# Earlier start of the second attention's first Q/K projection, inside the last chunk of the first expert layer: tensor, scalar, gpsimd and DMA-queue schedules

A Trainium2 kernel in raw Bass, reviewed for correctness before it was run.

## The reference

~~~python
import numpy as np
import jax
import jax.numpy as jnp
def _softmax(x, axis=-1):
    return jax.nn.softmax(x, axis=axis)
def _gelu(x):
    return jax.nn.gelu(x, approximate=True)
def _silu(x):
    return jax.nn.silu(x)
def _sigmoid(x):
    return jax.nn.sigmoid(x)
def _layernorm(x, axis=-1, eps=1e-05):
    m = jnp.mean(x, axis=axis, keepdims=True)
    v = jnp.var(x, axis=axis, keepdims=True)
    return (x - m) / jnp.sqrt(v + eps)
def _scatter_add(tgt, idx, src, axis=0):
    return tgt.at[idx].add(src)
def _segment_sum(src, seg, n):
    return jax.ops.segment_sum(src, seg, n)
kernel_name = 'mk_hybrid_d1_jaxref_r8_488964'
def setup_inputs(seed: int=0):
    np.random.seed(seed)
    _w = jnp.asarray
    def _L0_attn_a_setup():
        import jax, jax.numpy as jnp
        import numpy as np
        EPS = 1e-05
        NUM_HEADS = 16
        def _linear_attention(x, Wq, Wk, Wv, Wo, bo):
            B, L, E = x.shape
            H = NUM_HEADS
            D = E // H
            q = (x @ Wq.T).reshape(B, L, H, D)
            k = (x @ Wk.T).reshape(B, L, H, D)
            v = (x @ Wv.T).reshape(B, L, H, D)
            phi_q = jax.nn.elu(q) + 1.0
            phi_k = jax.nn.elu(k) + 1.0
            pq = jnp.moveaxis(phi_q, 1, 0)
            pk = jnp.moveaxis(phi_k, 1, 0)
            vt = jnp.moveaxis(v, 1, 0)
            S0 = jnp.zeros((B, H, D, D), x.dtype)
            z0 = jnp.zeros((B, H, D), x.dtype)
            def step(carry, inp):
                S, z = carry
                pq_t, pk_t, v_t = inp
                S = S + pk_t[..., :, None] * v_t[..., None, :]
                z = z + pk_t
                num = jnp.einsum('bhd,bhde->bhe', pq_t, S)
                den = jnp.sum(pq_t * z, axis=-1, keepdims=True) + EPS
                return ((S, z), num / den)
            (_, _), out = jax.lax.scan(step, (S0, z0), (pq, pk, vt))
            out = jnp.moveaxis(out, 0, 1).reshape(B, L, E)
            return out @ Wo.T + bo
        key = jax.random.key(seed)
        ks = jax.random.split(key, 6)
        B, L, E = (4, 512, 128)
        s = 1.0 / np.sqrt(E)
        return {'x': jax.random.normal(ks[0], (B, L, E), jnp.float32), 'Wq': jax.random.normal(ks[1], (E, E), jnp.float32) * s, 'Wk': jax.random.normal(ks[2], (E, E), jnp.float32) * s, 'Wv': jax.random.normal(ks[3], (E, E), jnp.float32) * s, 'Wo': jax.random.normal(ks[4], (E, E), jnp.float32) * s, 'bo': jnp.zeros((E,), jnp.float32)}
    _L0_attn_a_in = _L0_attn_a_setup()
    def _L0_attn_b_setup():
        import jax, jax.numpy as jnp
        import numpy as np
        B, N, D_MODEL, H = (4, 256, 128, 16)
        key = jax.random.key(seed)
        k1, k2, k3 = jax.random.split(key, 3)
        x = jax.random.normal(k1, (B, N, D_MODEL), dtype=jnp.float32)
        Wqkv = jax.random.normal(k2, (3 * D_MODEL, D_MODEL), dtype=jnp.float32) * 0.02
        bqkv = jnp.zeros((3 * D_MODEL,), dtype=jnp.float32)
        Wo = jax.random.normal(k3, (D_MODEL, D_MODEL), dtype=jnp.float32) * 0.02
        bo = jnp.zeros((D_MODEL,), dtype=jnp.float32)
        return {'x': x, 'Wqkv': Wqkv, 'bqkv': bqkv, 'Wo': Wo, 'bo': bo}
    _L0_attn_b_in = _L0_attn_b_setup()
    def _L0_ffn_setup():
        import jax, jax.numpy as jnp
        import numpy as np
        B, S, D = (1, 256, 128)
        E, F = (16, 128)
        NG, TKG, K = (4, 2, 4)
        NSH = 2
        SCALE = 2.5
        STD = 0.02
        EPG = E // NG
        def _route(x_flat, router_w, bias):
            logits = x_flat.astype(jnp.float32) @ router_w.T
            scores = jax.nn.sigmoid(logits)
            s = scores + bias[None, :]
            sg = s.reshape(-1, NG, EPG)
            group_score = jax.lax.top_k(sg, 2)[0].sum(-1)
            gidx = jax.lax.top_k(group_score, TKG)[1]
            gmask = jnp.sum(jax.nn.one_hot(gidx, NG, dtype=jnp.float32), axis=1) > 0
            emask = jnp.repeat(gmask, EPG, axis=1)
            masked = jnp.where(emask, s, -1.0)
            topk_idx = jax.lax.top_k(masked, K)[1]
            tw = jnp.take_along_axis(scores, topk_idx, axis=1)
            tw = tw / (tw.sum(-1, keepdims=True) + 1e-20)
            tw = tw * SCALE
            return (topk_idx, tw)
        key = jax.random.key(seed)
        ks = jax.random.split(key, 8)
        return {'hidden_states': jax.random.normal(ks[0], (B, S, D), jnp.float32), 'router_w': jax.random.normal(ks[1], (E, D), jnp.float32) * STD, 'bias': jnp.zeros((E,), jnp.float32), 'gate_w': jax.random.normal(ks[2], (E, D, F), jnp.float32) * STD, 'up_w': jax.random.normal(ks[3], (E, D, F), jnp.float32) * STD, 'down_w': jax.random.normal(ks[4], (E, F, D), jnp.float32) * STD, 'sh_gate_w': jax.random.normal(ks[5], (D, NSH * F), jnp.float32) * STD, 'sh_up_w': jax.random.normal(ks[6], (D, NSH * F), jnp.float32) * STD, 'sh_down_w': jax.random.normal(ks[7], (NSH * F, D), jnp.float32) * STD}
    _L0_ffn_in = _L0_ffn_setup()
    _d = {'L0_attn_a_x': _L0_attn_a_in['x'], 'L0_attn_a_Wq': _L0_attn_a_in['Wq'], 'L0_attn_a_Wk': _L0_attn_a_in['Wk'], 'L0_attn_a_Wv': _L0_attn_a_in['Wv'], 'L0_attn_a_Wo': _L0_attn_a_in['Wo'], 'L0_attn_a_bo': _L0_attn_a_in['bo'], 'L0_attn_b_Wqkv': _L0_attn_b_in['Wqkv'], 'L0_attn_b_bqkv': _L0_attn_b_in['bqkv'], 'L0_attn_b_Wo': _L0_attn_b_in['Wo'], 'L0_attn_b_bo': _L0_attn_b_in['bo'], 'L0_ffn_router_w': _L0_ffn_in['router_w'], 'L0_ffn_bias': _L0_ffn_in['bias'], 'L0_ffn_gate_w': _L0_ffn_in['gate_w'], 'L0_ffn_up_w': _L0_ffn_in['up_w'], 'L0_ffn_down_w': _L0_ffn_in['down_w'], 'L0_ffn_sh_gate_w': _L0_ffn_in['sh_gate_w'], 'L0_ffn_sh_up_w': _L0_ffn_in['sh_up_w'], 'L0_ffn_sh_down_w': _L0_ffn_in['sh_down_w']}
    _x0 = _d['L0_attn_a_x']
    _d['L0_attn_a_x'] = jax.random.normal(jax.random.fold_in(jax.random.key(seed), 1), (8, 256, 128), dtype=_x0.dtype)
    del _x0
    return _d
def reference(L0_attn_a_x, L0_attn_a_Wq, L0_attn_a_Wk, L0_attn_a_Wv, L0_attn_a_Wo, L0_attn_a_bo, L0_attn_b_Wqkv, L0_attn_b_bqkv, L0_attn_b_Wo, L0_attn_b_bo, L0_ffn_router_w, L0_ffn_bias, L0_ffn_gate_w, L0_ffn_up_w, L0_ffn_down_w, L0_ffn_sh_gate_w, L0_ffn_sh_up_w, L0_ffn_sh_down_w):
    def _L0_attn_a_ref(x, Wq, Wk, Wv, Wo, bo):
        import jax, jax.numpy as jnp
        import numpy as np
        EPS = 1e-05
        NUM_HEADS = 16
        def _linear_attention(x, Wq, Wk, Wv, Wo, bo):
            B, L, E = x.shape
            H = NUM_HEADS
            D = E // H
            q = (x @ Wq.T).reshape(B, L, H, D)
            k = (x @ Wk.T).reshape(B, L, H, D)
            v = (x @ Wv.T).reshape(B, L, H, D)
            phi_q = jax.nn.elu(q) + 1.0
            phi_k = jax.nn.elu(k) + 1.0
            pq = jnp.moveaxis(phi_q, 1, 0)
            pk = jnp.moveaxis(phi_k, 1, 0)
            vt = jnp.moveaxis(v, 1, 0)
            S0 = jnp.zeros((B, H, D, D), x.dtype)
            z0 = jnp.zeros((B, H, D), x.dtype)
            def step(carry, inp):
                S, z = carry
                pq_t, pk_t, v_t = inp
                S = S + pk_t[..., :, None] * v_t[..., None, :]
                z = z + pk_t
                num = jnp.einsum('bhd,bhde->bhe', pq_t, S)
                den = jnp.sum(pq_t * z, axis=-1, keepdims=True) + EPS
                return ((S, z), num / den)
            (_, _), out = jax.lax.scan(step, (S0, z0), (pq, pk, vt))
            out = jnp.moveaxis(out, 0, 1).reshape(B, L, E)
            return out @ Wo.T + bo
        return _linear_attention(x, Wq, Wk, Wv, Wo, bo)
    def _L0_attn_b_ref(x, Wqkv, bqkv, Wo, bo):
        import jax, jax.numpy as jnp
        import numpy as np
        B, N, D_MODEL, H = (4, 256, 128, 16)
        b, n, _ = x.shape
        qkv = x @ Wqkv.T + bqkv
        qkv = qkv.reshape(b, n, H, -1).transpose(0, 2, 1, 3)
        q, k, v = jnp.split(qkv, 3, axis=-1)
        scale = k.shape[-1] ** 0.5
        scores = jnp.einsum('bhqd,bhkd->bhqk', q, k) / scale
        attn = jax.nn.softmax(scores, axis=-1)
        out = jnp.einsum('bhqk,bhkd->bhqd', attn, v)
        out = out.transpose(0, 2, 1, 3).reshape(b, n, -1)
        return out @ Wo.T + bo
    def _L0_ffn_ref(hidden_states, router_w, bias, gate_w, up_w, down_w, sh_gate_w, sh_up_w, sh_down_w):
        import jax, jax.numpy as jnp
        import numpy as np
        B, S, D = (1, 256, 128)
        E, F = (16, 128)
        NG, TKG, K = (4, 2, 4)
        NSH = 2
        SCALE = 2.5
        STD = 0.02
        EPG = E // NG
        def _route(x_flat, router_w, bias):
            logits = x_flat.astype(jnp.float32) @ router_w.T
            scores = jax.nn.sigmoid(logits)
            s = scores + bias[None, :]
            sg = s.reshape(-1, NG, EPG)
            group_score = jax.lax.top_k(sg, 2)[0].sum(-1)
            gidx = jax.lax.top_k(group_score, TKG)[1]
            gmask = jnp.sum(jax.nn.one_hot(gidx, NG, dtype=jnp.float32), axis=1) > 0
            emask = jnp.repeat(gmask, EPG, axis=1)
            masked = jnp.where(emask, s, -1.0)
            topk_idx = jax.lax.top_k(masked, K)[1]
            tw = jnp.take_along_axis(scores, topk_idx, axis=1)
            tw = tw / (tw.sum(-1, keepdims=True) + 1e-20)
            tw = tw * SCALE
            return (topk_idx, tw)
        x = hidden_states.reshape(-1, D)
        topk_idx, tw = _route(x, router_w, bias)
        combine = (jax.nn.one_hot(topk_idx, E, dtype=tw.dtype) * tw[..., None]).sum(1)
        h = jnp.einsum('td,edf->etf', x, gate_w)
        u = jnp.einsum('td,edf->etf', x, up_w)
        y = jnp.einsum('etf,efd->etd', jax.nn.silu(h) * u, down_w)
        routed = jnp.einsum('etd,te->td', y, combine)
        sh = jax.nn.silu(x @ sh_gate_w) * (x @ sh_up_w) @ sh_down_w
        return (routed + sh).reshape(hidden_states.shape)
    x = L0_attn_a_x
    x = x + _L0_attn_a_ref(_layernorm(x, axis=-1), L0_attn_a_Wq, L0_attn_a_Wk, L0_attn_a_Wv, L0_attn_a_Wo, L0_attn_a_bo)
    x = x + _L0_ffn_ref(_layernorm(x, axis=-1), L0_ffn_router_w, L0_ffn_bias, L0_ffn_gate_w, L0_ffn_up_w, L0_ffn_down_w, L0_ffn_sh_gate_w, L0_ffn_sh_up_w, L0_ffn_sh_down_w)
    x = x + _L0_attn_b_ref(_layernorm(x, axis=-1), L0_attn_b_Wqkv, L0_attn_b_bqkv, L0_attn_b_Wo, L0_attn_b_bo)
    x = x + _L0_ffn_ref(_layernorm(x, axis=-1), L0_ffn_router_w, L0_ffn_bias, L0_ffn_gate_w, L0_ffn_up_w, L0_ffn_down_w, L0_ffn_sh_gate_w, L0_ffn_sh_up_w, L0_ffn_sh_down_w)
    return x
_drawn_inputs = setup_inputs
def setup_inputs(seed=0):
    import zlib
    import numpy as np
    out = dict(_drawn_inputs(seed))
    spreads = {'L0_attn_a_bo': (0.0, 0.1),
     'L0_attn_b_bqkv': (0.0, 0.434),
     'L0_attn_b_bo': (0.0, 0.1),
     'L0_ffn_bias': (0.0, 0.558)}
    factors = {'L0_attn_b_Wqkv': 7.571,
     'L0_ffn_router_w': 6.006,
     'L0_ffn_gate_w': 4.028,
     'L0_ffn_up_w': 3.983,
     'L0_ffn_down_w': 4.014,
     'L0_ffn_sh_gate_w': 3.547,
     'L0_ffn_sh_up_w': 3.482,
     'L0_ffn_sh_down_w': 3.498}
    for name, (base, spread) in spreads.items():
        noise = np.random.default_rng([zlib.crc32(name.encode()), seed]).standard_normal(out[name].shape)
        drawn = base * np.exp(spread * noise) if base else spread * noise
        out[name] = jnp.asarray(drawn.astype(out[name].dtype))
    for name, factor in factors.items():
        out[name] = (out[name] * factor).astype(out[name].dtype)
    return out
~~~

## The kernel before

This version passed the check below.

Parts that the change does not touch are left out, as marked.

~~~python
import concourse.bass as bass
from concourse import mybir
from contextlib import ExitStack
CBUFS = 4
class NormSems:
    def __init__(self, sem, prefix, shifted):
        if shifted:
            self.nb = sem(prefix + "nb")
        self.st = sem(prefix + "st")
        self.mv = sem(prefix + "mv")
        self.ve = sem(prefix + "ve")
        self.rs = sem(prefix + "rs")
        self.xn = sem(prefix + "xn")
        self.xt = sem(prefix + "xt")
        self.xs = sem(prefix + "xs")
        self.xl = sem(prefix + "xl")
class AttentionSems:
    def __init__(self, sem, prefix, k, rows_read):
        self.lo = sem(prefix + "lo")
        self.qw = sem(prefix + "qw")
        self.qr = rows_read
        self.xv = sem(prefix + "xv")
# ... lines 23 to 72 left out
def hybrid_block(nc, ins, out):
    f32 = mybir.dt.float32
    f32r = mybir.dt.float32r
    ALU = mybir.AluOpType
    ACT = mybir.ActivationFunctionType
    AX = mybir.AxisListType
    (x_in, wq_a, wk_a, wv_a, wo_a, bo_a, wqkv_b, bqkv_b, wo_b, bo_b,
     router_w, router_bias, gate_w, up_w, down_w, sh_gate, sh_up, sh_down) = ins
    P = 128
    BATCH, SEQ, DM = x_in.shape
    TOKENS = BATCH * SEQ
    TILES = TOKENS // P
    CT = 4
    CHUNK = CT * P
    CHUNKS = TILES // CT
    H = 16
    HD = DM // H
    HG = 4
    BPC = CHUNK // SEQ
    SLOTS = HG * BPC
    EXPERTS = router_w.shape[0]
    SHARED = 2
    UNITS = EXPERTS + SHARED
    GROUPS, TOP_GROUPS, TOP_K = 4, 2, 4
    EPG = EXPERTS // GROUPS
    ROUTE_SCALE = 2.5
    LN_EPS = 1e-5
    DEN_EPS = 1e-5
    SOFTMAX_SCALE = float(HD) ** -0.5
    BIG = 3e38
    PIECES, UPP = 6, 3
# ... lines 104 to 106 left out
    with ctx:
        def sb(name, shape, dt=f32):
            return ctx.enter_context(nc.sbuf_tensor(name, shape, dt))
        def sem(name):
            return ctx.enter_context(nc.semaphore(name))
        X = sb("X", [P, TILES, DM])
        XH = sb("XH", [P, TOKENS], f32r)
        XL = sb("XL", [P, TOKENS], f32r)
        CB = sb("CB", [EXPERTS, TOKENS])
        PQ = sb("PQ", [P, CHUNK])
        CS = sb("CS", [P, CBUFS, CHUNK])
        WH = sb("WH", [P, UNITS, 3, P], f32r)
        WL = sb("WL", [P, UNITS, 3, P], f32r)
        stage = sb("stage", [P, 2, UPP, 3, P])
        QS = sb("QS", [P, HG, CHUNK], f32r)
        KS = sb("KS", [P, HG, CHUNK], f32r)
        Q2 = sb("Q2", [P, 2, SEQ], f32r)
        PT = sb("PT", [P, 2, 4, CHUNK])
        V = sb("V", [P, 2, CT, H, 32])
        PHI = sb("PHI", [P, 2, CHUNK])
        HP = sb("HP", [P, 2, CHUNK], f32r)
        OTS = sb("OTS", [P, CHUNK])
        OTOK = sb("OTOK", [P, CT, DM])
        OTT = sb("OTT", [P, CHUNK])
        XN = sb("XN", [P, CT, DM])
        XS = sb("XS", [P, CHUNK])
        XV = sb("XV", [P, CHUNK])
        MEXP = sb("MEXP", [P, 2, 2, P])
        MASK = sb("MASK", [P, P])
        nat = stage[:, 0, :, :, :].rearrange("p a b c -> p (a b) c")
        QKR = [OTT[:, 0:DM], XS[:, 0:DM]]
        QKH = sb("QKH", [P, 2, DM], f32r)
        QKL = sb("QKL", [P, 2, DM], f32r)
        WQH = sb("WQH", [P, 2, DM], f32r)
        WQL = sb("WQL", [P, 2, DM], f32r)
        WV = sb("WV", [P, 2, DM])
        WO = sb("WO", [P, 2, DM])
        RT = sb("RT", [P, EXPERTS])
        BO = sb("BO", [P, 2, DM])
        BV = sb("BV", [P, H, HD])
        RB = sb("RB", [P, EXPERTS])
        BROW = OTS[0:1, 0:3 * DM]
        SROW = CB[0:1, 0:2 * DM].rearrange("p (w x) -> p w x", w=2)
        BIAS = sb("BIAS", [P, 2])
        EIGHTH = sb("EIGHTH", [P, 1])
        HEADS = sb("HEADS", [P, HG])
        ident = sb("ident", [P, P])
        STT_ = sb("LNST", [P, CT, 6])
        MV = sb("MV", [P, CT, 2])
        VE = sb("VE", [P, CT])
        RS = sb("RS", [P, CT])
        RM = sb("RM", [P, CT])
        NB = sb("NB", [P, CT])
        NEG = sb("NEG", [P, CT])
# ... lines 161 to 164 left out
        NH = sb("NH", [P, CT])
        EPS = sb("EPS", [P, CT])
        ONE = sb("ONE", [P, 1])
# ... lines 168 to 170 left out
        SUMS = sb("SUMS", [P, 4])
        SUM_EPS = sb("SUM_EPS", [P, 1])
        RDEN = sb("RDEN", [P, CT, 4])
        TH64 = sb("TH64", [P, TILES, EXPERTS])
        SC = sb("SC", [P, CT, EXPERTS])
        SB8 = sb("SB8", [P, CT * GROUPS, 8])
        TOP = sb("TOP", [P, CT * GROUPS, 8])
        HALF = sb("HALF", [P, 1])
        RSCALE = sb("RSCALE", [P, CT])
        pool_junk = sb("pool_junk", [P, 1])
        T1 = sb("T1", [P, CT * GROUPS])
        GE = sb("GE", [P, CT, GROUPS + 8 - TOP_GROUPS])
        GM = sb("GM", [P, CT, 8])
        GR = sb("GR", [P, CT, GROUPS + 8 - TOP_GROUPS])
        GMK = sb("GMK", [P, CT, GROUPS])
        T4 = sb("T4", [P, CT, EXPERTS])
        ME = sb("ME", [P, CT, EXPERTS + 8 - TOP_K])
        EM = sb("EM", [P, CT, 8])
        ER = sb("ER", [P, CT, EXPERTS + 8 - TOP_K])
        W = sb("W", [P, CT, EXPERTS])
        SM = sb("SM", [P, CT])
        SME = sb("SME", [P, CT])
        RSM = sb("RSM", [P, CT])
        C = sb("C", [P, CT, EXPERTS])
        combine = nc.dram_tensor("combine_rows", [2, EXPERTS, TOKENS], f32).ap()
        spread = nc.dram_tensor("head_rows", [2, 2, H, 4, HD, CHUNK], f32).ap()
        READ_A = 2 * 16 * (CHUNKS - 1)
        TH = PT[:, 0, 0:2, :]
        AB = PT[:, 0, 2:4, :]
        GG = PT[:, 1, 0:3, :]
        KX = CS
        PK = HP[:, 0, :].bitcast(f32)
        GH = QS[:, 1:4, :]
        GL = KS[:, 1:4, :]
        S4 = ctx.enter_context(nc.psum_tensor("bank0123", [P, 4, 512], f32))
        BANK = [S4[:, i, :] for i in range(4)]
        BANK += [ctx.enter_context(nc.psum_tensor(f"bank{i}", [P, 512], f32)) for i in range(4, 8)]
        S = BANK[0:4]
        OT, PJ, MT, TP = BANK[4:8]
        G = [BANK[0], BANK[1], BANK[4]]
        U = [BANK[2], BANK[3], BANK[5]]
        BLOCKS = RDEN
        TP0 = [OT, TP, TP, TP]
        Y = BANK[6]
# ... lines 215 to 237 left out
        LN = [NormSems(sem, f"ln{k}_", k != 2) for k in range(4)]
        s_rows_read = [sem(f"head_rows{j}_loaded") for j in range(4)]
        AT = [AttentionSems(sem, f"at{k}_", k, s_rows_read) for k in range(2)]
        s_row_buffer = [sem(f"combine_row{i}_loaded") for i in range(CBUFS)]
        FF = [ExpertSems(sem, f"ff{k}_", s_row_buffer) for k in range(2)]
# ... lines 243 to 259 left out
        LAST_PAIR = 0
        ITEMS = SLOTS * CHUNKS
        PAIRS = ITEMS // 2
        PIECE_SLOTS = [9, 9, 10, 12, 12, 13, 15, 15, 17, 17, 19, 19, 23, 23, 24, 25, 25, 30]
        POOL_ROUTE_SLOTS = [{24: (0,), 26: (2,), 28: (3,), 30: (5,), 32: (7,)},
                            {27: (0,), 28: (2,), 29: (3,), 31: (5,), 32: (7,)}]
        DVE_ROUTE_SLOTS = [{25: (1,), 26: (8,), 27: (2, 3), 29: (4, 5), 31: (6,)},
# ... lines 267 to 272 left out
        LINKS = 18
        WEIGHTS_SLOT = [34, 34]
        ROUTER_SLOT = [22, 26]
        def router_bank(k, c):
            return TP if k or c == CHUNKS - 1 else MT
        FIRST_SLOT = [0, 2]
        PROJECTION_SLOT = {2: 0, 4: 1}
        FEATURE_SLOT = {0: (0, 0)}
        for c, n in ((1, 4), (2, 12), (3, 19)):
            FEATURE_SLOT[n], FEATURE_SLOT[n + 1] = (0, c), (1, c)
        UNIT_SLOT = [36, 37]
        LATE_SLOTS = [{1: (36,), 2: (37,), 3: (38, 39), 4: (40,), 5: (41,), 6: (42,), 7: (43,), 9: (44,), 10: (45,),
# ... lines 285 to 287 left out
        LATE_UNITS = {2: (0, 1), 3: (2,), 4: (3, 4, 5), 5: (6, 7, 8, 9), 6: (10, 11, 12), 7: (13, 14), 10: (15, 16), 11: (17,)}
        POOL_ROUTE_AT = {False: {4: (0,), 7: (2,), 9: (3,), 11: (5,), 13: (7,)},
                         True: {0: (0,), 2: (2,), 4: (3,), 6: (5,), 8: (7,)}}
        DVE_ROUTE_AT = {False: {6: (1,), 7: (8,), 8: (2,), 9: (3,), 10: (4,), 11: (5,), 12: (6,)},
                        True: {1: (1, 8), 3: (2, 3), 5: (4, 5), 7: (6,)}}
        WEIGHTS_UNIT = {False: 14, True: 10}
        STATS_AT = {9: (0, 1), 10: (2, 3)}
        APPLY_AT = {13: (0, 1), 14: (2, 3)}
        def layers(eng, slot, unit):
            for k in range(2):
                for n in range(FIRST_SLOT[k], UNIT_SLOT[k]):
                    if k == 1:
                        for u in LATE_UNITS.get(n, ()):
                            unit(0, CHUNKS, u, False, True, False)
                    slot(k, n)
                for u in range(UNITS):
                    for n in LATE_SLOTS[k].get(u, ()):
                        slot(k, n)
                    unit(k, 0, u, True, False, True)
                with eng.Fori(1, CHUNKS - 1) as c:
                    for u in range(UNITS):
                        unit(k, c, u, True, True, True)
                for u in range(UNITS):
                    unit(k, CHUNKS - 1, u, True, True, False)
            for u in range(12):
                unit(1, CHUNKS, u, False, True, False)
        block = ctx.enter_context(nc.Block())
        @block.sync
        def _(sp):
# ... lines 317 to 334 left out
            def constant_rows():
                sp.wait_ge(s_cr, 1)
                for r in range(2):
                    for w, t in enumerate((QS, KS)):
                        sp.dma_start(spread[w, r, :, 3, :, :], t[:, 0, :].bitcast(f32)).then_inc(AT[0].qw, 16)
            def write_rows(A, c, w, low):
                for part in (2 - w,) if low else (0, 1 + w):
                    sp.dma_start(spread[w, c % 2, :, part, :, :], PHI[:, w, :] if low else HP[:, w, :].bitcast(f32))\
                      .then_inc(A.qw, 16)
            def first_rows(c):
                A = AT[0]
                for w in range(2):
                    sp.wait_ge(A.hi, 2 * (c - 1) + w + 1)
                    write_rows(A, c, w, False)
                    sp.wait_ge(A.lo, 2 * (c - 1) + w + 1)
                    write_rows(A, c, w, True)
                sp.wait_ge(A.qw, 16 * (4 + 6 * c))
                for j in range(HG):
                    if c > 1:
                        sp.wait_ge(A.s1, 4 * (SLOTS * (c - 1) + 2 * j + 2))
                    for w, t in enumerate((QS, KS)):
                        sp.dma_start(t[:, j, :].bitcast(f32),
                                     spread[w, c % 2, HG * j:HG * (j + 1)].rearrange("h s c t -> (h s c) t"))\
                          .then_inc(A.qr[j], 16)
            def spread_rows(c):
                A = AT[1]
                for w in range(2):
                    sp.wait_ge(A.px, 2 * c + w + 1)
                    write_rows(A, c, w, False)
                    sp.wait_ge(A.lo, 2 * c + w + 1)
                    write_rows(A, c, w, True)
                sp.wait_ge(A.qw, 16 * 6 * (c + 1))
                for j in range(HG):
                    if c:
                        sp.wait_ge(A.s2[LAST_PAIR], 2 * (SLOTS * (c - 1) + 2 * j + 2))
                    elif j:
                        sp.wait_ge(FF[0].d, UNITS * CHUNKS - 3 + j)
                    for w, t in enumerate((QS, KS)):
                        sp.dma_start(t[:, j, :].bitcast(f32),
                                     spread[w, c % 2, HG * j:HG * (j + 1)].rearrange("h s c t -> (h s c) t"))\
                          .then_inc(A.qr[j], 16)
            def store(c):
                sp.wait_ge(FF[1].res, c + 1)
                sp.dma_start(out_tiles[:, bass.ds(c * CT, CT), :], X[:, bass.ds(c * CT, CT), :]).then_inc(s_out, 16)
            def rows(k, c):
                A, F = AT[k], FF[k]
                sp.wait_ge(A.cb, c + 1)
                sp.dma_start(combine[k, :, c * CHUNK:(c + 1) * CHUNK], CB[:, c * CHUNK:(c + 1) * CHUNK]).then_inc(F.cr, 16)
                sp.wait_ge(F.cr, 16 * (c + 1))
                for e in range(EXPERTS):
                    n = c * EXPERTS + e
                    if n >= CBUFS:
                        sp.wait_ge(F.b, n - CBUFS + 1)
                    elif k == 1:
                        sp.wait_ge(FF[0].b, EXPERTS * CHUNKS)
                    else:
                        sp.wait_ge(A.s1, 4 * ITEMS)
                    sp.dma_start(CS[:, n % CBUFS, :], combine[k, e, c * CHUNK:(c + 1) * CHUNK].partition_broadcast(P))\
                      .then_inc(F.cl[n % CBUFS], 16)
                    if k == 1 and c and e == EXPERTS // 2:
                        store(c - 1)
            piece(0)
            piece(1)
            constant_rows()
            for c in range(1, CHUNKS):
                first_rows(c)
                if c < CHUNKS - 1:
                    piece(2 * c)
                    piece(2 * c + 1)
            for c in range(CHUNKS):
                rows(0, c)
            for c in range(CHUNKS):
                spread_rows(c)
            for c in range(CHUNKS):
                rows(1, c)
            store(CHUNKS - 1)
            sp.wait_ge(s_out, 16 * CHUNKS)
        @block.gpsimd
        def _(pool):
            pool.memset(ident[:, :], 0.0).then_inc(s_id, 1)
            pool.wait_ge(s_id, 1)
            pool.affine_select(out=ident[:, :], in_=ident[:, :], compare_op=ALU.not_equal, fill=1.0, base=0,
                               pattern=[[-1, P]], channel_multiplier=1).then_inc(s_id, 1)
            pool.memset(NH[:, :], -0.5)
            pool.memset(EPS[:, :], LN_EPS)
            pool.memset(ONE[:, :], 1.0)
            pool.memset(NEG[:, :], -1.0).then_inc(s_pc, 1)
# ... lines 422 to 428 left out
            pool.affine_select(out=BLOCKS[:, :, :], in_=BLOCKS[:, :, :], compare_op=ALU.is_ge, fill=0.0, base=0,
                               pattern=[[-HD, HG], [-32, 4]], channel_multiplier=1).then_inc(s_pc, 1)
            pool.wait_ge(s_pc, 3)
            pool.affine_select(out=BLOCKS[:, :, :], in_=BLOCKS[:, :, :], compare_op=ALU.is_ge, fill=0.0, base=HD - 1,
                               pattern=[[HD, HG], [32, 4]], channel_multiplier=-1).then_inc(s_pc, 1)
            def first_power(c):
                pool.wait_ge(LN[0].mv, c + 1)
# ... lines 436 to 534 left out
            def value_rows(k, c):
                A = AT[k]
# ... lines 537 to 539 left out
                pool.tensor_tensor(XV[:, :], ch(XH, c, CHUNK).bitcast(f32), ch(XL, c, CHUNK).bitcast(f32),
                                   ALU.add).then_inc(A.xv, 1)
            def rows_low(c, w):
                pool.wait_ge(AT[1].px, 2 * c + w + 1)
                pool.tensor_tensor(PHI[:, w, :].bitcast(f32r), PHI[:, w, :], HP[:, w, :].bitcast(f32),
                                   ALU.subtract).then_inc(AT[1].lo, 1)
            def first_low(w, c):
                pool.wait_ge(AT[0].ph, 2 * c + w + 1)
# ... lines 548 to 550 left out
                pool.tensor_tensor(PHI[:, w, :].bitcast(f32r), PHI[:, w, :], HP[:, w, :].bitcast(f32),
                                   ALU.subtract).then_inc(AT[0].lo, 1)
            def qk_low():
                pool.wait_ge(s_qkh, 1)
# ... lines 555 to 563 left out
            def slot(k, n):
                A, L, Lnext = AT[k], LN[2 * k], LN[2 * k + 1]
                c, g = n // SLOTS, n % SLOTS
                cur = 0 <= n < ITEMS
                def head_keys(j):
                    if n == 2:
# ... lines 570 to 573 left out
                if k == 0:
                    if 2 <= n < 1 + HG:
                        head_keys(n - 1)
                    if n in NORM0_POWER:
# ... lines 578 to 589 left out
                    for q, at in enumerate(PIECE_SLOTS):
                        if at == n:
                            pool.wait_ge(s_wh, q + 1)
                            pool.tensor_tensor(three_of(WL[:, q, :, :]), three_of(stage[:, q // UPP % 2, q % UPP, :, :]),
                                               three_of(WH[:, q, :, :]).bitcast(f32), ALU.subtract).then_inc(s_wl, 1)
                    if cur and g == 0:
                        value_rows(0, c)
                    if n >= 5 and n - 1 in FEATURE_SLOT:
                        first_low(*FEATURE_SLOT[n - 1])
                else:
                    if g - 1 in PROJECTION_SLOT and c + 1 < CHUNKS:
                        rows_low(c + 1, PROJECTION_SLOT[g - 1])
                    if g == 3 and c + 1 < CHUNKS:
                        value_rows(1, c + 1)
                if cur and g == 6:
                    if k == 0 and c == 0:
                        pool.wait_ge(s_bc, 16 * 4)
# ... lines 607 to 610 left out
                if n >= 21 and g == 5 and c - 2 < CHUNKS:
                    pool.wait_ge(Lnext.xs, c - 1)
                    pool.tensor_tensor(ch(XL, c - 2, CHUNK), XS[:, :], ch(XH, c - 2, CHUNK).bitcast(f32),
                                       ALU.subtract).then_inc(Lnext.xl, 1)
                for part in POOL_ROUTE_SLOTS[k].get(n, ()):
                    route(A, 0, part)
            def unit(k, c, u, cur, prev, more):
                F = FF[k]
                n = c * UNITS + u
                if cur if u >= 1 else prev:
                    pool.wait_ge(F.gh, n)
                    if u >= 4 or prev:
                        pool.wait_ge(F.d, n - 3)
                    pool.tensor_tensor(GL[:, (u - 1) % 3, :], GG[:, (u - 1) % 3, :],
                                       GH[:, (u - 1) % 3, :].bitcast(f32), ALU.subtract).then_inc(F.gl, 1)
                if prev and u == 12 and k == 0:
                    norm_pool(LN[2], c - 1)
                if k == 0 and prev and not cur and u in APPLY_AT:
                    pool.wait_ge(LN[2].rs, c)
                    pool.wait_ge(LN[2].xt, c - 1)
                    for t in APPLY_AT[u]:
                        i = pool.tensor_scalar(XN[:, t, :], X[:, (c - 1) * CT + t, :], MV[:, t, 0:1], RS[:, t:t + 1],
                                               ALU.subtract, ALU.mult)
                    i.then_inc(LN[2].xn, 1)
                if k == 0 and cur and prev and not more:
                    if u == 6:
                        value_rows(1, 0)
                    if u in (8, 10):
                        rows_low(0, u // 2 - 4)
                if prev and u == 17 and k == 0:
                    pool.wait_ge(LN[2].xs, c)
                    pool.tensor_tensor(ch(XL, c - 1, CHUNK), XS[:, :], ch(XH, c - 1, CHUNK).bitcast(f32),
                                       ALU.subtract).then_inc(LN[2].xl, 1)
                if more:
                    for part in POOL_ROUTE_AT[prev].get(u, ()):
                        route(AT[k], c + 1, part)
            layers(pool, slot, unit)
        @block.scalar
        def _(act):
            for m in range(3):
                act.dma_start(nat[:, 4 + m, :], wqkv_b[m * P:(m + 1) * P, :]).then_inc(s_natb, 16)
            act.dma_start(nat[:, 7, :], wo_b).then_inc(s_natb, 16)
            act.dma_start(nat[0:EXPERTS, 8, :], router_w).then_inc(s_natb, 16)
            act.dma_start(BROW[:, :], bqkv_b.rearrange("(a n) -> a n", a=1)).then_inc(s_row, 16)
# ... lines 655 to 661 left out
            def first_high_half(c):
                act.wait_ge(LN[0].xt, c + 1)
                act.activation(XH[:, c * CHUNK:(c + 1) * CHUNK], TP0[c][:, :], ACT.Copy).then_inc(LN[0].xs, 1)
            first_high_half(0)
            def first_scale(c, part):
# ... lines 667 to 673 left out
            def unpack():
                act.wait_ge(s_wt, 2)
                act.wait_ge(s_pc, 1)
                wqkv_t = TP[:, 0:3 * DM].rearrange("p (h c) -> p h c", h=H)
                for w in range(2):
                    act.activation(QKR[w].rearrange("p (h c) -> p h c", h=H), wqkv_t[:, :, HD * w:HD * (w + 1)], ACT.Copy)
                act.activation(WV[:, 1, :].rearrange("p (h c) -> p h c", h=H), wqkv_t[:, :, 2 * HD:3 * HD], ACT.Copy)
                act.activation(WO[:, 1, :], TP[:, 3 * DM:4 * DM], ACT.Copy).then_inc(s_w1, 1)
            def qk_high():
                act.wait_ge(s_w1, 1)
# ... lines 684 to 693 left out
            def halves(L, c):
                act.wait_ge(L.xt, c + 1)
                act.activation(ch(XH, c, CHUNK), TP[:, :], ACT.Copy)
                act.activation(XS[:, :], TP[:, :], ACT.Copy).then_inc(L.xs, 1)
            def biased_rows(c, w, bank):
                act.wait_ge(AT[1].pj, 2 * c + w + 1)
                if c:
                    act.wait_ge(AT[1].qw, 16 * 6 * c)
                act.activation(HP[:, w, :], bank[:, :], ACT.Identity, bias=BIAS[:, w:w + 1])
                act.activation(PHI[:, w, :], bank[:, :], ACT.Identity, bias=BIAS[:, w:w + 1]).then_inc(AT[1].px, 1)
            def slot(k, n):
                A, L, Lnext = AT[k], LN[2 * k], LN[2 * k + 1]
# ... lines 706 to 724 left out
                def probabilities(x, i):
                    if not 0 <= i < ITEMS:
                        return
                    if x == 1 and i == 0:
# ... lines 729 to 787 left out
                else:
# ... lines 789 to 791 left out
                    if g - 1 in PROJECTION_SLOT and c + 1 < CHUNKS:
                        biased_rows(c + 1, PROJECTION_SLOT[g - 1], PJ)
                    probabilities(0, n - 4)
                    output()
                if n >= 14 and g == 6 and c - 1 < CHUNKS:
                    act.wait_ge(A.e1, c)
                    act.activation(OTT[:, :], TP[:, :], ACT.Copy).then_inc(A.ott, 1)
                if n >= 19 and g == 3 and c - 2 < CHUNKS:
                    act.wait_ge(Lnext.nb, 2 * (c - 1))
# ... lines 801 to 811 left out
            def unit(k, c, u, cur, prev, more):
                F, A = FF[k], AT[k]
                n = c * UNITS + u
                if cur:
                    act.wait_ge(F.g, n + 1)
                    if u < SHARED and prev:
                        product_read(act, F, c - 1, u)
                    if u == 0 and not prev:
                        act.wait_ge(A.pv, ITEMS - 1)
                    act.activation(TH[:, u, :] if u < SHARED else G[u % 3][:, :], G[u % 3][:, :], ACT.Silu).then_inc(F.th, 1)
                if cur if u >= 1 else prev:
                    act.wait_ge(F.gg, n)
                    if u >= 4 or prev:
                        act.wait_ge(F.d, n - 3)
                    act.activation(GH[:, (u - 1) % 3, :], GG[:, (u - 1) % 3, :], ACT.Copy).then_inc(F.gh, 1)
                if prev and u == 2:
                    act.wait_ge(F.d, UNITS * c)
                    act.activation(OTT[:, :], Y[:, :], ACT.Copy).then_inc(F.yt, 1)
                if prev and u == 16 and k == 0:
                    halves(LN[2], c - 1)
                if k == 0 and cur and prev and not more and u in (7, 9):
                    biased_rows(0, u // 2 - 3, TP)
                if more and u == WEIGHTS_UNIT[prev] + 1:
                    act.wait_ge(A.e5, c + 2)
                    act.activation(ch(CB, c + 1, CHUNK), TP[0:EXPERTS, :], ACT.Copy).then_inc(A.cb, 1)
            layers(act, slot, unit)
        @block.tensor
        def _(pe):
            def three(out, wh, wl, vh, vl, start=True, stop=True):
                pe.matmul(out, wh, vh, start=start, stop=False)
                pe.matmul(out, wh, vl, start=False, stop=False)
                return pe.matmul(out, wl, vh, start=False, stop=stop)
            def keep_busy(times):
                for _ in range(times):
                    pe.matmul(BANK[1][:, 0:P], ident[:, :], ident[:, :], start=True, stop=True)
            pe.wait_ge(s_id, 2)
            keep_busy(12)
# ... lines 849 to 853 left out
            def turn(L, c):
                for t in range(CT):
                    i = pe.transpose(TP[:, P * t:P * (t + 1)], XN[:, t, :], ident[:, :])
                i.then_inc(L.xt, 1)
            def first_turn(c):
# ... lines 859 to 865 left out
            for m in range(4):
                pe.transpose(TP[:, P * m:P * (m + 1)], nat[:, 4 + m, :], ident[:, :])
            pe.transpose(BANK[3][:, 0:EXPERTS], nat[0:EXPERTS, 8, :], ident[0:EXPERTS, 0:EXPERTS]).then_inc(s_wt, 1)
            keep_busy(1)
            def bias_columns():
                pe.wait_ge(s_row2, 1)
                for w in range(2):
                    i = pe.matmul(TP[:, w:w + 1], SROW[:, w, :], ident[0:1, 0:1], start=True, stop=True)
                i.then_inc(s_col, 1)
            pe.wait_ge(s_wql, 1)
            def projection(c, w, bank):
                if w == 0:
                    pe.wait_ge(LN[2].xl, c + 1)
# ... lines 879 to 882 left out
                else:
                    pe.wait_ge(AT[1].px, 2 * c + w)
                if c == 1 and w == 0:
                    pe.wait_ge(FF[0].gg, UNITS * CHUNKS)
                three(bank[:, :], QKH[:, w, :], QKL[:, w, :], ch(XH, c, CHUNK), ch(XL, c, CHUNK)).then_inc(AT[1].pj, 1)
            def values(k, c, bank):
                pe.wait_ge(AT[k].xv, c + 1)
                for t in range(CT):
                    m = pe.matmul(bank[:, P * t:P * (t + 1)], XV[:, P * t:P * (t + 1)], WV[:, k, :], start=True, stop=True)
                m.then_inc(AT[k].vm, 1)
            def slot(k, n):
# ... lines 894 to 903 left out
                def products(i):
# ... lines 905 to 915 left out
                    for h in range(4):
# ... lines 917 to 919 left out
                        if i and h == 2:
                            pe.wait_ge(A.mk, 2 * i)
                        pe.matmul(S[h][:, 0:SEQ], keys[r, j, k0:k0 + P], queries[r, q0:q0 + SEQ], start=True, stop=True)
                        pe.matmul(S[h][:, SEQ:SEQ + P], keys[r, j, k0 + P:k0 + SEQ], queries[r, q0 + P:q0 + SEQ],
                                  start=True, stop=True).then_inc(A.s1, 1)
                def scores(x, i):
                    if not 0 <= i < ITEMS:
# ... lines 927 to 993 left out
                def output_turn():
# ... lines 995 to 1002 left out
                    if k == 1 and q == 2:
                        pe.wait_ge(LN[2].xs, CHUNKS)
                    if k == 0 and q == 0:
                        pe.wait_ge(s_cd, 4)
# ... lines 1007 to 1014 left out
                    if g == 5 and c >= 2:
                        pe.wait_ge(Lnext.xs, c - 1)
                    for t in range(CT):
                        m = pe.transpose(TP[:, P * t:P * (t + 1)], OTS[:, P * t:P * (t + 1)], ident[:, :])
# ... lines 1019 to 1024 left out
                def side_steps():
# ... lines 1026 to 1034 left out
                    if n >= 14 and g == 6 and c - 1 < CHUNKS:
                        pe.wait_ge(A.nm, HG * c)
                        for t in range(CT):
                            m = pe.transpose(TP[:, P * t:P * (t + 1)], OTOK[:, t, :], ident[:, :])
                        m.then_inc(A.e1, 1)
                    if n >= 16 and g == 0 and c - 2 < CHUNKS:
                        pe.wait_ge(A.ott, c - 1)
                        if c <= CHUNKS:
                            pe.wait_ge(A.nm, HG * (c - 1) + 1)
                        for t in range(CT):
                            m = pe.matmul(TP[:, P * t:P * (t + 1)], OTT[:, P * t:P * (t + 1)], WO[:, k, :],
                                          start=True, stop=True)
                        m.then_inc(A.e2, 1)
                    if n >= 20 and g == 4 and c - 2 < CHUNKS:
                        pe.wait_ge(Lnext.xn, 2 * (c - 1))
                        if c <= CHUNKS:
                            pe.wait_ge(A.nm, HG * (c - 1) + 3)
                        elif k == 0:
                            pe.wait_ge(A.res, CHUNKS)
# ... lines 1054 to 1056 left out
                    if k == 0 and n >= 22 and g == 6:
                        pe.wait_ge(Lnext.xs, c - 1)
                        if c == 2:
                            pe.wait_ge(A.ph, 2 * CHUNKS)
                        router(router_bank(k, (n - ROUTER_SLOT[k]) // SLOTS))
                    if k == 1 and n >= 26 and g == 2:
                        pe.wait_ge(Lnext.xs, c - 2)
                        if c <= CHUNKS:
                            pe.wait_ge(A.nm, HG * (c - 1) + 2)
                        elif c == CHUNKS + 1:
                            pe.wait_ge(A.res, CHUNKS)
# ... lines 1068 to 1084 left out
                else:
# ... lines 1086 to 1090 left out
                    if g in PROJECTION_SLOT and c + 1 < CHUNKS:
                        projection(c + 1, PROJECTION_SLOT[g], PJ)
                    elif g == 6 and c + 1 < CHUNKS:
                        pe.wait_ge(A.px, 2 * c + 4)
                        values(1, c + 1, PJ)
                    scores(1, n - 2)
# ... lines 1097 to 1109 left out
            def unit(k, c, u, cur, prev, more):
                F, A, L = FF[k], AT[k], LN[2 * k + 1]
                n = c * UNITS + u
                if cur:
                    if u == 0:
                        pe.wait_ge(L.xl, c + 1)
                    if u == 0 and not prev:
                        if k == 0:
                            pe.wait_ge(A.mk, 2 * ITEMS)
                            pe.wait_ge(A.fb, 2 * ITEMS)
                            pe.wait_ge(s_wl, UNITS)
                        else:
                            pe.wait_ge(A.ex[0], ITEMS)
                            pe.wait_ge(A.ex[1], ITEMS)
                    if u == 2 and not prev:
                        pe.wait_ge(A.ot, PAIRS)
                        pe.wait_ge(A.cb, 1)
# ... lines 1127 to 1137 left out
                    three(U[u % 3][:, :], WH[:, w, 1, :], WL[:, w, 1, :], vh, vl).then_inc(F.u, 1)
                if cur if u >= 3 else prev:
                    du = (u - 3) % UNITS
                    w = weights_of(du)
                    pe.wait_ge(F.gl, n - 2)
                    if du == 0 and prev:
                        pe.wait_ge(F.yt, c)
                    if du == 0 and not prev and k == 1:
                        pe.wait_ge(A.q2, ITEMS)
                    if du == 0 and not prev and k == 0:
                        pe.wait_ge(A.th, CHUNKS - 1)
                    three(Y[:, :], WH[:, w, 2, :], WL[:, w, 2, :], GH[:, du % 3, :], GL[:, du % 3, :],
                          start=(du == 0), stop=(du == UNITS - 1)).then_inc(F.d, 1)
                if prev and u == 4:
                    pe.wait_ge(F.yt, c)
                    for t in range(CT):
                        i = pe.transpose(TP[:, P * t:P * (t + 1)], OTT[:, P * t:P * (t + 1)], ident[:, :])
                    i.then_inc(F.e1, 1)
                if prev and u == 15 and k == 0:
                    pe.wait_ge(LN[2].xn, 2 * c)
                    if more:
                        pe.wait_ge(A.cb, c + 2)
                    if cur and not more:
                        pe.wait_ge(AT[1].vd, 1)
                    if not cur:
                        pe.wait_ge(AT[1].nm, 2)
                    turn(LN[2], c - 1)
                if k == 0 and cur and prev and not more:
                    if u == 6:
                        pe.wait_ge(F.res, c)
                    if u in (6, 8):
                        projection(0, u // 2 - 3, TP)
                    if u == 10:
                        pe.wait_ge(AT[1].px, 2)
                        values(1, 0, TP)
                if more and u == WEIGHTS_UNIT[prev]:
                    if prev:
                        pe.wait_ge(F.res, c)
                    else:
                        pe.wait_ge(A.th, CHUNKS)
                    routing_weights(A, c + 1, TP)
            layers(pe, slot, unit)
        @block.vector
        def _(dve):
            def norm_stats(L, c):
                dve.memset(junk[:, :], 0.0)
                for t in range(CT):
                    i = dve.bn_stats(out=STT_[:, t, :], in_=X[:, bass.ds(c * CT + t, 1), :].rearrange("p a d -> p (a d)"))
                i.then_inc(L.st, 1)
# ... lines 1187 to 1208 left out
            def low_half(L, c):
                dve.wait_ge(L.xs, c + 1)
                dve.tensor_tensor(ch(XL, c, CHUNK), TP[:, :], ch(XH, c, CHUNK).bitcast(f32), ALU.subtract).then_inc(L.xl, 1)
            def first_stats(c):
                dve.wait_ge(s_x if c else s_x0, 16)
# ... lines 1214 to 1227 left out
            def first_low_half(c):
                dve.wait_ge(LN[0].xs, c + 1)
                part = slice(c * CHUNK, (c + 1) * CHUNK)
                dve.tensor_tensor(XL[:, part], TP0[c][:, :], XH[:, part].bitcast(f32), ALU.subtract).then_inc(LN[0].xl, 1)
# ... lines 1232 to 1300 left out
            def slot(k, n):
# ... lines 1302 to 1355 left out
                def residual():
                    dve.wait_ge(A.e2, c - 1)
                    dve.wait_ge(A.bo, c - 1)
                    rows = tiles(c - 2).rearrange("p a d -> p (a d)")
                    dve.tensor_tensor(rows, TP[:, :], rows, ALU.add).then_inc(A.res, 1)
                def side_steps():
                    if n >= 16 and g == 0 and c - 2 < CHUNKS:
# ... lines 1363 to 1369 left out
                if k == 0:
                    if n in NORM0_LOW:
                        first_low_half(NORM0_LOW[n])
                    if n == 7:
                        dve.wait_ge(s_col, 1)
                        dve.tensor_copy(BIAS[:, :], TP[:, 0:2]).then_inc(s_cd, 1)
                    if 0 <= n - 3 < ITEMS:
                        diagonal_blocks(0, n - 3)
# ... lines 1378 to 1397 left out
            def unit(k, c, u, cur, prev, more):
                F = FF[k]
# ... lines 1400 to 1436 left out
_INS = ['L0_attn_a_x', 'L0_attn_a_Wq', 'L0_attn_a_Wk', 'L0_attn_a_Wv', 'L0_attn_a_Wo', 'L0_attn_a_bo', 'L0_attn_b_Wqkv',
        'L0_attn_b_bqkv', 'L0_attn_b_Wo', 'L0_attn_b_bo', 'L0_ffn_router_w', 'L0_ffn_bias', 'L0_ffn_gate_w', 'L0_ffn_up_w',
        'L0_ffn_down_w', 'L0_ffn_sh_gate_w', 'L0_ffn_sh_up_w', 'L0_ffn_sh_down_w']
_OUTS = [((8, 256, 128), 'float32')]
def kernel(**inputs):
# ... lines 1442 to 1447 left out
    for name in _INS:
        a = _np.ascontiguousarray(inputs[name])
        arrays[f"in_{name}_dram"] = a
        args.append(nc.dram_tensor(f"in_{name}_dram", a.shape, _mybir.dt.from_np(a.dtype), kind="ExternalInput").ap())
    shape, dtype = _OUTS[0]
    out = nc.dram_tensor("out_0_dram", shape, _mybir.dt.from_np(_np.dtype(dtype)), kind="ExternalOutput").ap()
# ... lines 1454 to 1457 left out
~~~

## The change

The change brings forward the chunk-0 query and key projection of the second attention, so that its spread through DRAM overlaps more of the first expert layer. In the last expert chunk the projections move from units 6 and 8 to units 0 and 2. The biased evacuations move to units 1 and 3, and the low halves to units 2 and 4. The sync queue now writes those rows between combine-row broadcasts and loads head group 0 early. Groups 1 to 3 are read back after the broadcasts, since the expert layer still uses their buffers. The waits that protect bank `TP` are rearranged to match the new order.

~~~diff
--- before.py
+++ after.py
@@ -355,25 +355,31 @@
                     for w, t in enumerate((QS, KS)):
                         sp.dma_start(t[:, j, :].bitcast(f32),
                                      spread[w, c % 2, HG * j:HG * (j + 1)].rearrange("h s c t -> (h s c) t"))\
                           .then_inc(A.qr[j], 16)
-            def spread_rows(c):
+            def high_rows(c, w):
+                sp.wait_ge(AT[1].px, 2 * c + w + 1)
+                write_rows(AT[1], c, w, False)
+            def low_rows(c, w):
+                sp.wait_ge(AT[1].lo, 2 * c + w + 1)
+                write_rows(AT[1], c, w, True)
+            def read_rows(c, groups):
                 A = AT[1]
-                for w in range(2):
-                    sp.wait_ge(A.px, 2 * c + w + 1)
-                    write_rows(A, c, w, False)
-                    sp.wait_ge(A.lo, 2 * c + w + 1)
-                    write_rows(A, c, w, True)
                 sp.wait_ge(A.qw, 16 * 6 * (c + 1))
-                for j in range(HG):
+                for j in groups:
                     if c:
                         sp.wait_ge(A.s2[LAST_PAIR], 2 * (SLOTS * (c - 1) + 2 * j + 2))
                     elif j:
                         sp.wait_ge(FF[0].d, UNITS * CHUNKS - 3 + j)
                     for w, t in enumerate((QS, KS)):
                         sp.dma_start(t[:, j, :].bitcast(f32),
                                      spread[w, c % 2, HG * j:HG * (j + 1)].rearrange("h s c t -> (h s c) t"))\
                           .then_inc(A.qr[j], 16)
+            def spread_rows(c):
+                for w in range(2):
+                    high_rows(c, w)
+                    low_rows(c, w)
+                read_rows(c, range(HG))
             def store(c):
                 sp.wait_ge(FF[1].res, c + 1)
                 sp.dma_start(out_tiles[:, bass.ds(c * CT, CT), :], X[:, bass.ds(c * CT, CT), :]).then_inc(s_out, 16)
             def rows(k, c):
@@ -392,8 +398,15 @@
                     sp.dma_start(CS[:, n % CBUFS, :], combine[k, e, c * CHUNK:(c + 1) * CHUNK].partition_broadcast(P))\
                       .then_inc(F.cl[n % CBUFS], 16)
                     if k == 1 and c and e == EXPERTS // 2:
                         store(c - 1)
+                    if k == 0 and c == CHUNKS - 1:
+                        if e in (5, 8):
+                            high_rows(0, e // 3 - 1)
+                        if e in (6, 9):
+                            low_rows(0, e // 3 - 2)
+                        if e == 11:
+                            read_rows(0, (0,))
             piece(0)
             piece(1)
             constant_rows()
             for c in range(1, CHUNKS):
@@ -402,9 +415,10 @@
                     piece(2 * c)
                     piece(2 * c + 1)
             for c in range(CHUNKS):
                 rows(0, c)
-            for c in range(CHUNKS):
+            read_rows(0, range(1, HG))
+            for c in range(1, CHUNKS):
                 spread_rows(c)
             for c in range(CHUNKS):
                 rows(1, c)
             store(CHUNKS - 1)
@@ -634,10 +648,10 @@
                     i.then_inc(LN[2].xn, 1)
                 if k == 0 and cur and prev and not more:
                     if u == 6:
                         value_rows(1, 0)
-                    if u in (8, 10):
-                        rows_low(0, u // 2 - 4)
+                    if u in (2, 4):
+                        rows_low(0, u // 2 - 1)
                 if prev and u == 17 and k == 0:
                     pool.wait_ge(LN[2].xs, c)
                     pool.tensor_tensor(ch(XL, c - 1, CHUNK), XS[:, :], ch(XH, c - 1, CHUNK).bitcast(f32),
                                        ALU.subtract).then_inc(LN[2].xl, 1)
@@ -828,10 +842,10 @@
                     act.wait_ge(F.d, UNITS * c)
                     act.activation(OTT[:, :], Y[:, :], ACT.Copy).then_inc(F.yt, 1)
                 if prev and u == 16 and k == 0:
                     halves(LN[2], c - 1)
-                if k == 0 and cur and prev and not more and u in (7, 9):
-                    biased_rows(0, u // 2 - 3, TP)
+                if k == 0 and cur and prev and not more and u in (1, 3):
+                    biased_rows(0, u // 2, TP)
                 if more and u == WEIGHTS_UNIT[prev] + 1:
                     act.wait_ge(A.e5, c + 2)
                     act.activation(ch(CB, c + 1, CHUNK), TP[0:EXPERTS, :], ACT.Copy).then_inc(A.cb, 1)
             layers(act, slot, unit)
@@ -1149,8 +1163,10 @@
                     three(Y[:, :], WH[:, w, 2, :], WL[:, w, 2, :], GH[:, du % 3, :], GL[:, du % 3, :],
                           start=(du == 0), stop=(du == UNITS - 1)).then_inc(F.d, 1)
                 if prev and u == 4:
                     pe.wait_ge(F.yt, c)
+                    if k == 0 and cur and not more:
+                        pe.wait_ge(AT[1].px, 2)
                     for t in range(CT):
                         i = pe.transpose(TP[:, P * t:P * (t + 1)], OTT[:, P * t:P * (t + 1)], ident[:, :])
                     i.then_inc(F.e1, 1)
                 if prev and u == 15 and k == 0:
@@ -1162,14 +1178,14 @@
                     if not cur:
                         pe.wait_ge(AT[1].nm, 2)
                     turn(LN[2], c - 1)
                 if k == 0 and cur and prev and not more:
-                    if u == 6:
+                    if u == 0:
+                        pe.wait_ge(LN[2].xs, c)
+                    if u in (0, 2):
+                        projection(0, u // 2, TP)
+                    if u == 10:
                         pe.wait_ge(F.res, c)
-                    if u in (6, 8):
-                        projection(0, u // 2 - 3, TP)
-                    if u == 10:
-                        pe.wait_ge(AT[1].px, 2)
                         values(1, 0, TP)
                 if more and u == WEIGHTS_UNIT[prev]:
                     if prev:
                         pe.wait_ge(F.res, c)
~~~

## The check

The check is the build for the chip, then a run in the instruction-level simulator with its race detector on. The run must end, and the outputs must be finite and agree with the reference within bounds. The ways it can end:

A. it passes
B. a data race: two accesses to the same memory (SBUF, PSUM or DRAM) that nothing orders, a PSUM bank conflict among them
C. a semaphore race: a wait that different increments can meet, or an increment or clear that is not ordered with a wait and can change what the wait sees
D. deadlock or hang: instructions wait on each other for ever, whether the build finds the cycle, the simulator stops, or the run times out
E. NaN or inf turns up in an output or on the way
F. wrong values: finite, but they differ from the reference by more than the check allows
G. a read of memory that was never written or still holds another tile's data, or an access out of bounds
H. the build refuses the kernel: no space, an operand or instruction that the hardware rules do not allow, or a check of the builder such as low-precision accumulation
I. the chip stops the program with an error

## The review, before the run

Sizes: 2048 tokens, `CHUNKS` = 4, `UNITS` = 18, `SLOTS` = 8. The changed branch `k == 0 and cur and prev and not more` runs once, at c = 3.

**PSUM bank TP, the main risk.** In trip c = 2 the tensor engine fills `TP` with the output turn (u = 4), `routing_weights` (u = 10) and `turn(LN[2], c - 1)` (u = 15). The scalar engine empties the last of these at u = 16 through `halves(LN[2], c - 1)`. In the new order the next writer is `projection(0, 0, TP)` at c = 3, u = 0. It needs proof that the c = 2 halves have been read.

The guard is `if u == 0: pe.wait_ge(LN[2].xs, c)`, which is `xs >= 3`. `halves` adds one per call:
- The c = 0 trip has `prev` false, so it adds none.
- c = 1, u = 16 handles chunk 0 and brings xs to 1.
- c = 2, u = 16 handles chunk 1 and brings xs to 2.
- c = 3, u = 16 handles chunk 2 and brings xs to 3.

On reaching c = 3, u = 0, xs can be at most 2. The third increment sits behind `act.wait_ge(L.xt, c + 1)`, here `xt >= 3`. The third `xt` comes from `turn(LN[2], 2)`, which the same tensor stream issues at c = 3, u = 15, after the blocked wait.

Chunk 2 cannot be normalised yet in any case. Its last down products (du = 16, 17) are issued at u = 1 and u = 2 of this trip. The residual, the norm and the turn all follow from them.

Each engine runs its own stream and meets the others only through semaphores (the Trainium skill, "Trainium Architecture — The Big Picture"), so nothing can step past this wait. The scalar engine stops at u = 1 on `act.wait_ge(F.g, n + 1)`, and the other engines stall behind it. The value that protects the bank is `c - 1` = 2.

Other users of the count agree on one increment per chunk. Gpsimd's `pool.wait_ge(LN[2].xs, c)` stands at u = 17, after the trip's own `halves`. `output_turn` waits for `CHUNKS` in total. The shown increments of `LN[2].xs` come only from `halves` in `unit`. Slots of k = 0 use LN[0] and LN[1], and slots of k = 1 come later.

**Rest of the new order, supposing that wait were met.**
- `projection(0, 1, TP)` at u = 2 waits `px >= 1`, from the scalar engine at u = 1. Safe.
- The output turn at u = 4 waits `AT[1].px >= 2`, produced at u = 3. Safe.
- `values(1, 0, TP)` at u = 10 waits `F.res >= 3`, so the residual has read `TP`. The `vd` wait before the u = 15 turn is kept. Safe.
- Index maps: `u // 2` gives 0, 1 for u = 1, 3. `u // 2 - 1` gives 0, 1 for u = 2, 4. `e // 3 - 1` gives 0, 1 for e = 5, 8. `e // 3 - 2` gives 0, 1 for e = 6, 9. Correct.
- `AT[1].qw`: three writes per w, six in total, 96, as `read_rows(0, …)` expects.
- Early group 0 lands in `QS[:, 0]` and `KS[:, 0]`. `GH` and `GL` occupy slots 1 to 3, and the first attention's reads ended at `A.s1 >= 4 * ITEMS`. Groups 1 to 3 still wait `FF[0].d >= 70`, `71`, `72`. Safe.
- The sync queue's new waits for px and lo at e = 5 to 9 need only units 1 to 4. Those units do not depend on later broadcasts. No cycle there.
- Shapes, dtypes and arithmetic are unchanged.

No moved access runs before the blocked wait, so no new race can show first. The least trusted place is `pe.wait_ge(LN[2].xs, c)` at u = 0.

Chances: A 4%, B 2%, C 1%, D 90%, E 0.5%, F 1%, G 0.5%, H 0.5%, I 0.5%.

Forecast: D.

## The result

The version deadlocked.

~~~text
DeadlockException: Deadlock detected!
simulate(): machine quiescent with 5 timeline(s) still parked — deadlock:
  core 0 I-1024: parked on SemWait { wait: SyncWait { sync_type: semaphore, id: 235, ant_name: Some("ff0_gh"), wait_mode: sem_ge_imm, wait_value: Some(55), wait_reg: None }, receive_overhead_ns: 8 }
  core 0 I-2149: parked on SemWait { wait: SyncWait { sync_type: semaphore, id: 229, ant_name: Some("ff0_g"), wait_mode: sem_ge_imm, wait_value: Some(56), wait_reg: None }, receive_overhead_ns: 4 }
  core 0 I-271: parked on SemWait { wait: SyncWait { sync_type: semaphore, id: 233, ant_name: Some("ff0_b"), wait_mode: sem_ge_imm, wait_value: Some(49), wait_reg: None }, receive_overhead_ns: 0 }
  core 0 I-4479: parked on SemWait { wait: SyncWait { sync_type: semaphore, id: 148, ant_name: Some("ln2_xs"), wait_mode: sem_ge_imm, wait_value: Some(3), wait_reg: None }, receive_overhead_ns: 12 }
  core 0 I-7924: parked on SemWait { wait: SyncWait { sync_type: semaphore, id: 232, ant_name: Some("ff0_th"), wait_mode: sem_ge_imm, wait_value: Some(56), wait_reg: None }, receive_overhead_ns: 11 }
  Core 0: ACT waits for PE, PE waits for ACT.
  The program has branches, so an instruction said to be still to come may never run.
  Core 0: ACT is stuck at I-2149 (EventSemaphore, just before kernel.py:835): ff0_g (Sem229) is 55 and must be >= 56. PE I-4486 (Matmult, kernel.py:857) would add 1, but comes 6 instructions after I-4479, where PE is stuck; 16 more instructions would add to it.
  Core 0: PE is stuck at I-4479 (EventSemaphore, just before kernel.py:855): ln2_xs (Sem148) is 2 and must be >= 3. ACT I-2239 (Activation, kernel.py:711) would add 1, but comes 55 instructions after I-2149, where ACT is stuck; 1 more instruction would add to it.
  Core 0: SP is stuck at I-271 (DMACopy, kernel.py:398): ff0_b (Sem233) is 48 and must be >= 49. DVE I-7928 (TensorTensor, kernel.py:1431) would add 1, but comes 3 instructions after I-7924, where DVE is stuck; 15 more instructions would add to it.
  Core 0: DVE is stuck at I-7924 (EventSemaphore, just before kernel.py:1426): ff0_th (Sem232) is 55 and must be >= 56. ACT I-2150 (Activation, kernel.py:835) would add 1, but comes 1 instruction after I-2149, where ACT is stuck; 16 more instructions would add to it.
  Core 0: PL is stuck at I-1024 (EventSemaphore, just before kernel.py:638): ff0_gh (Sem235) is 54 and must be >= 55. ACT I-2153 (Activation, kernel.py:840) would add 1, but comes 3 instructions after I-2149, where ACT is stuck; 17 more instructions would add to it.
~~~

## The repair

A later version passed the same check. Against the failing version:

~~~diff
--- before.py
+++ after.py
@@ -1174,19 +1174,19 @@
                     if more:
                         pe.wait_ge(A.cb, c + 2)
                     if cur and not more:
                         pe.wait_ge(AT[1].vd, 1)
                     if not cur:
                         pe.wait_ge(AT[1].nm, 2)
                     turn(LN[2], c - 1)
                 if k == 0 and cur and prev and not more:
                     if u == 0:
-                        pe.wait_ge(LN[2].xs, c)
+                        pe.wait_ge(LN[2].xs, c - 1)
                     if u in (0, 2):
                         projection(0, u // 2, TP)
                     if u == 10:
                         pe.wait_ge(F.res, c)
                         values(1, 0, TP)
                 if more and u == WEIGHTS_UNIT[prev]:
                     if prev:
                         pe.wait_ge(F.res, c)
                     else:
~~~

## Why

The fault is one wait value on the tensor engine, in the reworked `k == 0 and cur and prev and not more` branch. The line is `pe.wait_ge(LN[2].xs, c)`, placed under `if u == 0:`. That line runs once, at c = 3, so the wait is for 3.

`halves(LN[2], c - 1)` on the scalar engine gives one increment per call, at u = 16 of a unit pass with `prev` true. The call at c = 1 brings `ln2_xs` to 1, c = 2 to 2, c = 3 to 3, and the drain pass at c = 4 to 4. When the tensor engine comes to c = 3, u = 0, only the first two are available without its further progress. The tool shows exactly this: "ln2_xs (Sem148) is 2 and must be >= 3".

In code order the waiter is early and the holder late:
- The tensor engine waits at the end of unit c = 3, u = 0.
- The increment it needs stands in the scalar stream at c = 3, u = 16.
- Before that, at c = 3, u = 1, the scalar engine runs `act.wait_ge(F.g, n + 1)`. Here n = 3 · 18 + 1 = 55, so it wants 56, and the tool prints "ff0_g (Sem229) is 55 and must be >= 56".
- The 56th increment of `F.g` is the tensor engine's work at c = 3, u = 1, behind its own blocked wait. The tool places it "6 instructions after I-4479, where PE is stuck".

That closes the cycle, which the tool puts as "ACT waits for PE, PE waits for ACT". A second chain would hold it even without the first. The `halves` at c = 3 waits for the third `LN[2].xt`, which the tensor engine gives in `turn(LN[2], c - 1)` at u = 15 of the same trip.

The other three engines are followers:
- The vector engine wants `ff0_th` at 56, which the scalar engine would give one instruction after its blocked wait.
- Gpsimd wants `ff0_gh` at 55, also from the scalar engine in unit 1.
- The sync queue wants `ff0_b` at 49. From `n - CBUFS + 1` = 49, n = 52, which is c = 3, e = 4. It therefore never reached the new `high_rows` calls at e = 5.

The repair changes only this value, to `pe.wait_ge(LN[2].xs, c - 1)`, which is 2. That count comes from the scalar engine at c = 2, u = 16, after the tensor engine's turn at c = 2, u = 15. Both lie before the waiter in their own streams, so the cycle is gone.

It is a cure and not a silencing. The last `TP` contents to protect before `projection(0, 0, TP)` are the chunk-1 turn, and the second `halves` is what reads them. Its increment sits on the second of its two copies, after both reads. The repaired version passed the whole check, race detector and values included. So the other moved lines (early row writes, early read of group 0, `px` wait at u = 4, `F.res` wait at u = 10) stand unchanged in a passing kernel and had no part in the fault.

The evidence does not settle whether the wait could be dropped altogether, since some waits of the tensor stream are left out.

## On a chip

The same cycle would hang a chip, since the engines' in-order streams would wait on semaphore values that can never come. This rests on the counts in the code and on the Trainium skill's "Debugging Trainium Hangs", which lists an unsatisfiable set of semaphore waits among the causes of a kernel hang; no chip run is shown.

## The review in hindsight

The review was right, in letter and in cause. The deciding step was to count `LN[2].xs` by trips and compare it with the one trip where the wait runs: "On reaching c = 3, u = 0, xs can be at most 2."

It then placed the third increment at c = 3, u = 16 and found the turn it needs at u = 15 of the same trip, after the wait. It also predicted where the scalar engine would stop, at u = 1 on `act.wait_ge(F.g, n + 1)`, and the tool shows that wait at 56. The value it gave as sufficient, `c - 1` = 2, is the one the repair uses.

Its pass over the remaining order is supported by the later version, which keeps all those lines and passed. One thing it could have added is why the old code needed no such wait. The old projection at u = 6 came after the turn at u = 4, and that turn waits `F.yt` at 3. The scalar engine gives this at c = 3, u = 2, after its c = 2 `halves` in the same stream. Moving the projection to u = 0 put it ahead of that cover.

## What to carry to other kernels

When work moves earlier inside a pipelined trip, recount every wait in it from the new position: which increments lie before that point in the producer's own stream, and which need the waiter to go on. A count that is right late in a trip can be one too high at its start, because this trip's increment has not happened yet. To pick the value, name, for each engine, the last earlier use of the buffer that must be finished, and look for an increment that the completion of that use gives. Then check that its producer does not sit behind something the waiter issues later.
